# A change to a kernel

A Trainium2 kernel in Tile for eight cores. Each change is traced through the code before it is run; then its result is given, and at the end why.

## The inputs

From the reference program:

~~~python
kernel_name = 'mk_macaron_d1_jaxref_r8_ecfd3b'
~~~

The reference program's inputs, by name, type and shape, before any split over the cores:

~~~text
L0_attn_x: bfloat16 [8, 256, 128]
L0_attn_Wq: bfloat16 [512, 128]
L0_attn_Wk: bfloat16 [512, 128]
L0_attn_Wv: bfloat16 [1024, 128]
L0_attn_Wg: bfloat16 [1024, 128]
L0_attn_Wo: bfloat16 [128, 1024]
L0_attn_gn_weight: bfloat16 [1024]
L0_attn_gn_bias: bfloat16 [1024]
L0_ffn_ln1_g: bfloat16 [128]
L0_ffn_ln1_b: bfloat16 [128]
L0_ffn_w_qkv: bfloat16 [128, 384]
L0_ffn_b_qkv: bfloat16 [384]
L0_ffn_w_o: bfloat16 [128, 128]
L0_ffn_b_o: bfloat16 [128]
L0_ffn_ln2_g: bfloat16 [128]
L0_ffn_ln2_b: bfloat16 [128]
L0_ffn_gate_w: bfloat16 [128, 8]
L0_ffn_gate_b: bfloat16 [8]
L0_ffn_W1: bfloat16 [8, 128, 512]
L0_ffn_b1: bfloat16 [8, 512]
L0_ffn_W2: bfloat16 [8, 512, 128]
L0_ffn_b2: bfloat16 [8, 128]
~~~

## The kernel

This version passes the check below.

~~~python
from types import SimpleNamespace
import numpy as np
import ml_dtypes
import concourse.bass as bass
import concourse.tile as tile
from concourse import mybir
F32 = mybir.dt.float32
BF = mybir.dt.bfloat16
I32 = mybir.dt.int32
AF = mybir.ActivationFunctionType
ALU = mybir.AluOpType
AX = mybir.AxisListType
EPS = 1e-5
LIMIT = 60.0
SC = 8.0 ** -0.5
CF = 0.25
KB = 1.0 / (128.0 * CF)
MESH = ("core_a", "core_b", "hbm")
def input_shard_spec():
    return {"L0_attn_x": (MESH, None, None)}
def _tables():
    p = np.arange(128)
    t = np.arange(256, dtype=np.float64)
    inv = 1.0 / 10000.0 ** ((p % 32) * 2 / 64.0)
    ang = t[None, :] * inv[:, None]
    sgn = np.where(p % 64 < 32, -1.0, 1.0)[:, None]
    tab = np.zeros((128, 4, 2, 2, 256))
    for ot in range(4):
        h = ot * 2 + p // 64
        s = np.log2(1.0 - 2.0 ** (-5.0 - h))
        gq = 2.0 ** (t[None, :] * s[:, None]) / 8.0
        gk = 2.0 ** (-t[None, :] * s[:, None])
        tab[:, ot, 0, 0] = np.cos(ang) * gq
        tab[:, ot, 0, 1] = np.sin(ang) * gq * sgn
        tab[:, ot, 1, 0] = np.cos(ang) * gk
        tab[:, ot, 1, 1] = np.sin(ang) * gk * sgn
    return tab.reshape(128, -1).astype(np.float32).astype(ml_dtypes.bfloat16)
def kernel(tc, ins, outs):
    nc = tc.nc
    out = outs[0]
    I = {k.replace("L0_", ""): v for k, v in ins.items()}
    with tc.sbuf_pool(name="w", bufs=1) as W, tc.sbuf_pool(name="act", bufs=1) as P, \
            tc.sbuf_pool(name="rot", bufs=3) as R2, tc.sbuf_pool(name="hid", bufs=5) as RH, \
            tc.psum_pool(name="pa", bufs=2) as PA, tc.psum_pool(name="pb", bufs=4) as PB:
        cnt = [0]
        def pa(dt=F32):
            cnt[0] += 1
            return PA.tile([128, 1024], dt, tag="A", name=f"pa{cnt[0]}")
        def pb(dt=F32, n=512):
            cnt[0] += 1
            return PB.tile([128, n], dt, tag="B", name=f"pb{cnt[0]}")
        def sb(shape, dt, name):
            cnt[0] += 1
            return P.tile(shape, dt, name=f"{name}_{cnt[0]}")
        def wt(shape, dt, name):
            return W.tile(shape, dt, name=name)
        with tc.manual_schedule():
            body(nc, tc, I, W, R2, RH, pa, pb, sb, wt)
            x3 = body.x3
            every = W.tile([128, 8, 2, 128], BF, name="every")
            with tc.collective(replica_groups=[list(range(8))], shared_outs=[every[:]], sems=2) as cc:
                for a in range(2):
                    cc.remote_dma_broadcast_einops(every[:, :, a, :], x3[:, 128 * a:128 * a + 128],
                                                   remote_sem=cc.sems[a], repeat="R p f -> S p R f")
                for a in range(2):
                    cc.wait_inc(cc.sems[a], 16, acquire=[every[:, :, a, :]])
        nc.sync.dma_start(out=out[:, :, :].rearrange("r (p a) d -> p r a d", a=2), in_=every[:])
def body(nc, tc, I, W, R2, RH, pa, pb, sb, wt):
    V, S, G, T = nc.vector, nc.scalar, nc.gpsimd, nc.tensor
    with tc.manual_schedule():
        S.preload_act_table_set("natural_log_exp_and_others")
        tab_d = nc.inline_tensor(_tables(), name="tab_d")
        x0 = wt([128, 2, 128], BF, "x0")
        vb = wt([128, 8], BF, "vb")
        vg = wt([8, 2, 128], BF, "vg")
        wqkv = wt([128, 384], BF, "wqkv")
        w1 = wt([128, 8, 512], BF, "w1")
        w2 = wt([128, 8, 4, 128], BF, "w2")
        b1b = wt([128, 8, 512], BF, "b1b")
        woTf = wt([128, 128], BF, "woTf")
        wo_f = wt([128, 128], BF, "wo_f")
        gw_b = wt([128, 8], BF, "gw_b")
        gb_bc = wt([128, 8], BF, "gb_bc")
        b2r = wt([8, 128], BF, "b2r")
        nv = wt([128, 8, 128], BF, "nv")
        wqT = wt([128, 2, 2, 512], BF, "wqT")
        wgT = wt([128, 1024], BF, "wgT")
        tab = wt([128, 4, 2, 2, 256], BF, "tab")
        woT = wt([128, 8, 128], BF, "woT")
        def ld(dst, src):
            nc.sync.dma_start(out=dst, in_=src)
        def ldv(c0, name, n=1):
            nc.sync.dma_start(out=vb[:, c0:c0 + n], in_=I[name].rearrange("(c p) -> p c", p=128),
                              allow_slow_non_contiguous=True)
        def ldt(dst, name):
            nc.sync.dma_start_transpose(out=dst, in_=I[name][:, :])
        def ldw1(e, n):
            e = slice(e, e + n)
            nc.sync.dma_start(out=w1[:, e], in_=I["ffn_W1"][e].rearrange("e d f -> d e f"))
        def ldw2(e, n):
            e = slice(e, e + n)
            nc.sync.dma_start(out=w2[:, e], in_=I["ffn_W2"][e].rearrange("e (p j) d -> p e j d", j=4))
        def ldb1(e, n):
            nc.sync.dma_start(out=b1b[:, e:e + n, :].rearrange("p e f -> p (e f)"),
                              in_=I["ffn_b1"][e:e + n].rearrange("e f -> (e f)").rearrange("(o n) -> o n", o=1)
                              .to_broadcast([128, 512 * n]))
        def ldgb():
            nc.sync.dma_start(out=gb_bc[:],
                              in_=I["ffn_gate_b"].rearrange("(o d) -> o d", o=1).to_broadcast([128, 8]))
        def ldtab(ot):
            nc.sync.dma_start(out=tab[:, ot].rearrange("p b c t -> p (b c t)"), in_=tab_d[:, 1024 * ot:1024 * ot + 1024])
        ones = wt([128, 128], BF, "ones")
        m16 = wt([128, 16], BF, "m16")
        ident = wt([128, 128], BF, "ident")
        epsc = wt([128, 2], F32, "epsc")
        warm = wt([128, 512], BF, "warm")
        M4 = wt([128, 4, 128], BF, "M4")
        m4 = wt([128, 4], BF, "m4")
        cen = wt([128, 128], BF, "cen")
        identf = wt([128, 128], F32, "identf")
        cmask = wt([128, 128], BF, "cmask")
        sel = wt([128, 8, 128], BF, "sel")
        ebig = wt([128, 8, 128], BF, "ebig")
        v9s = [wt([128, 2, 16, 9], BF, f"v9_{i}") for i in range(2)]
        safes = [wt([128, 2, 128], BF, f"safe{i}") for i in range(2)]
        V.memset(ones[:], 1.0)
        def c_m16():
            G.affine_select(out=m16[:], in_=ones[:, 0:16], pattern=[[-8, 16]], compare_op=ALU.is_ge, fill=0.0, base=0,
                            channel_multiplier=1)
            G.affine_select(out=m16[:], in_=m16[:], pattern=[[8, 16]], compare_op=ALU.is_ge, fill=0.0, base=7,
                            channel_multiplier=-1)
        def c_id():
            G.affine_select(out=ident[:], in_=ones[:], pattern=[[-1, 128]], compare_op=ALU.is_equal, fill=0.0, base=0,
                            channel_multiplier=1)
        def c_eps():
            V.memset(epsc[:, 0:1], EPS)
            V.memset(epsc[:, 1:2], EPS * EPS)
        def c_warm():
            V.memset(warm[:], 0.0)
        def c_M4():
            V.tensor_reduce(out=m4[:], in_=m16[:].rearrange("p (g j) -> p j g", j=4), axis=AX.X, op=ALU.max)
            V.tensor_copy(M4[:], m4[:].unsqueeze(2).to_broadcast([128, 4, 128]))
        def heat(n):
            if n:
                wp = pb()
                T.matmul(wp[:], lhsT=warm[:, 0:128], rhs=warm[:], start=True, stop=True)
        vc = wt([128, 7], F32, "vc")
        def col(i):
            return vc[:, i:i + 1]
        def c_vb():
            V.tensor_copy(vc[:, 0:5], vb[:, 0:5])
        def c_v9(n):
            G.memset(v9s[n][:], 1.0)
        def c_idf():
            G.tensor_copy(identf[:], ident[:])
        def c_cen():
            G.tensor_scalar_add(cen[:], ident[:], -1.0 / 128)
        def c_lc():
            G.tensor_copy(vc[:, 5:7], vb[:, 5:7])
            G.tensor_scalar_mul(bkb[:], vb[:, 6:7], KB)
            G.tensor_scalar(LC[:], cen[:], col(5), bkb[:], ALU.mult, ALU.add)
        def c_cb(i):
            c = (4, 6, 7)[i]
            G.tensor_copy(cb_[:, i, :], vb[:, c:c + 1].to_broadcast([128, 128]))
        def c_safe(n):
            G.memset(safes[n][:], 0.0)
        def c_gwg():
            G.tensor_scalar_mul(gwg[:], gw_b[:], col(5))
        def c_ebig():
            G.memset(ebig[:], 0.0)
            G.memset(ebig[:].rearrange("p h c -> p (h c)")[:, 0:1024:129], 1.0 / 128)
        def c_sel():
            G.affine_select(out=sel[:], in_=ones[:].unsqueeze(1).to_broadcast([128, 8, 128]),
                            pattern=[[-1, 8], [0, 128]], compare_op=ALU.is_equal, fill=0.0, base=0,
                            channel_multiplier=1)
        def c_cmask():
            G.affine_select(out=cmask[:], in_=ones[:], pattern=[[1, 128]], compare_op=ALU.is_ge, fill=0.0, base=0,
                            channel_multiplier=-1)
        def copy(eng, dst, src, bias=None):
            if eng is S:
                S.copy(dst, src) if bias is None else S.activation(dst, src, AF.Identity, bias=bias)
            else:
                eng.tensor_copy(dst, src) if bias is None else eng.tensor_scalar_add(dst, src, bias)
        w1a = wt([128, 8, 512], BF, "w1a")
        LC = wt([128, 128], BF, "LC")
        bkb = wt([128, 1], F32, "bkb")
        gwg = wt([128, 8], F32, "gwg")
        bobs = wt([128, 264], F32, "bobs")
        bobc, bob, gbb = bobs[:, 0:128], bobs[:, 128:256], bobs[:, 256:264]
        woc = wt([128, 128], BF, "woc")
        cb_ = wt([128, 3, 128], BF, "colb")
        pp = {}
        def w1m(e):
            pp["w1", e] = ps = pb()
            T.matmul(ps[:], lhsT=LC[:], rhs=w1[:, e, :], start=True, stop=True)
        def w1e(e):
            V.scalar_tensor_tensor(w1a[:, e, :], b1b[:, e, :], KB, pp["w1", e][:], ALU.mult, ALU.add)
        def wocm():
            pp["woc"] = ps = pb()
            T.matmul(ps[:, 0:128], lhsT=woTf[:], rhs=cen[:], start=True, stop=True)
        def woce(eng):
            copy(eng, woc[:], pp["woc"][:, 0:128])
        def smallm():
            pp["small"] = ps = pb()
            T.matmul(ps[:, 0:128], lhsT=cb_[:, 0, :], rhs=woc[:], start=True, stop=False)
            T.matmul(ps[:, 0:128], lhsT=cb_[:, 2, :], rhs=cen[:], start=False, stop=True)
            T.matmul(ps[:, 128:256], lhsT=cb_[:, 0, :], rhs=wo_f[:], start=True, stop=False)
            T.matmul(ps[:, 128:256], lhsT=cb_[:, 2, :], rhs=ident[:], start=False, stop=True)
            T.matmul(ps[:, 256:264], lhsT=cb_[:, 1, :], rhs=gw_b[:], start=True, stop=False)
            T.matmul(ps[:, 256:264], lhsT=ident[:], rhs=gb_bc[:], start=False, stop=True)
        def smalle(eng):
            copy(eng, bobs[:], pp["small"][:, 0:264])
        wvT = wt([128, 8, 128], BF, "wvT")
        wow = wt([128, 8, 128], BF, "wow")
        wob = wt([128, 8, 128], BF, "wob")
        gnc = wt([128, 2, 8], F32, "gnc")
        def rotw(w, s, eng):
            o = wqT[:, w, 0, :].rearrange("p (b s i) -> p b s i", s=2, i=32)
            r = wqT[:, w, 1, :].rearrange("p (b s i) -> p b s i", s=2, i=32)
            copy(eng, r[:, :, s, :], o[:, :, 1 - s, :])
        def wvm(half):
            pp["wv", half] = ps = pb()
            for h in range(4):
                T.matmul(ps[:, 128 * h:128 * h + 128], lhsT=nv[:, 4 * half + h, :], rhs=cen[:], start=True, stop=True)
        def wve(half, eng):
            copy(eng, wvT[:, 4 * half:4 * half + 4, :].rearrange("p a b -> p (a b)"), pp["wv", half][:])
        def gnm():
            pp["gn"] = ps = pb(BF, 1024)
            for i in range(2):
                T.transpose(ps[:, 8 * i:8 * i + 8], vg[:, i, :], ident[0:8, 0:8])
        def gne(eng):
            copy(eng, gnc[:].rearrange("p a b -> p (a b)"), pp["gn"][:, 0:16])
        def wosc(i, k, eng):
            hs = slice(4 * k, 4 * k + 4)
            dst = (wow, wob)[i]
            eng.tensor_tensor(out=dst[:, hs], in0=woT[:, hs],
                              in1=gnc[:, i, hs].unsqueeze(2).to_broadcast([128, 4, 128]), op=ALU.mult)
        def stats(xt, mv, a):
            st = sb([128, 6], F32, "st")
            V.bn_stats(out=st[:], in_=xt[:, a, :])
            V.bn_aggr(out=mv[:, a, :], in_=st[:])
        def rstd(dst, src, scale=1.0, bias=None):
            l = sb([128, src.shape[-1]], F32, "l")
            S.activation(l[:], src, AF.Ln, bias=epsc[:, 0:1] if bias is None else bias, scale=scale)
            S.activation(dst, l[:], AF.Exp, scale=-0.5)
        shared = {"PT": sb([128, 2, 2, 16, 128], BF, "PT"), "q4": sb([128, 2, 4, 128], BF, "q4")}
        def ffn(xin, n, last):
            q_ = lambda a: slice(128 * a, 128 * a + 128)
            mv = sb([128, 2, 2], F32, "mv")
            r2 = sb([128, 2], F32, "r2")
            r1 = sb([128, 2], F32, "r1")
            h = sb([128, 2, 128], BF, "h")
            hT = sb([128, 256], BF, "hT")
            hp, qp = {}, {}
            qs = sb([128, 256], BF, "qs")
            kT = sb([128, 256], BF, "kT")
            q4 = shared["q4"]
            xp = sb([128, 2, 128], F32, "xp")
            v9 = v9s[n]
            def st(a):
                stats(xin, mv, a)
            def rl2(a):
                rstd(r2[:, a:a + 1], mv[:, a, 1:2], 1.0 + EPS, epsc[:, 1:2])
            def rl1():
                rstd(r1[:], mv[:, :, 1])
            def hn(a):
                V.tensor_scalar(h[:, a, :], xin[:, a, :], mv[:, a, 0:1], r2[:, a:a + 1], ALU.subtract, ALU.mult)
            def ht(a):
                hp[a] = pb(BF, 1024)
                T.transpose(hp[a][:, 0:128], h[:, a, :], ident[:])
            def hte(a, eng):
                if eng is S:
                    S.activation(hT[:, q_(a)], hp[a][:, 0:128], AF.Identity, bias=col(1), scale=col(0))
                else:
                    V.tensor_scalar(hT[:, q_(a)], hp[a][:, 0:128], col(0), col(1), ALU.mult, ALU.add)
            def mask_q(a, eng):
                eng.tensor_tensor(out=q4[:, a], in0=M4[:], in1=qs[:, q_(a)].unsqueeze(1).to_broadcast([128, 4, 128]),
                                  op=ALU.mult)
            def qm(a):
                qp[a] = pb()
                T.matmul(qp[a][:, 0:128], lhsT=wqkv[:, 0:128], rhs=hT[:, q_(a)], start=True, stop=True)
            def km(a):
                if a == 0:
                    qp["k"] = pa()
                T.matmul(qp["k"][:, 512 * a:512 * a + 128], lhsT=wqkv[:, 128:256], rhs=hT[:, q_(a)], start=True,
                         stop=True)
            def vm(a):
                if a == 0:
                    qp["v"] = pa()
                T.matmul(qp["v"][:, 512 * a:512 * a + 128], lhsT=hT[:, q_(a)], rhs=wqkv[:, 256:384], start=True,
                         stop=True)
            def xpv(a, eng):
                eng.tensor_scalar(xp[:, a, :], xin[:, a, :], mv[:, a, 0:1], r1[:, a:a + 1], ALU.subtract, ALU.mult)
            def qe(a, eng):
                copy(eng, qs[:, q_(a)], qp[a][:, 0:128], col(2))
            def ke(a, eng):
                copy(eng, kT[:, q_(a)], qp["k"][:, 512 * a:512 * a + 128])
            def ve(a, eng):
                copy(eng, v9[:, a, :, 0:8], qp["v"][:, 512 * a:512 * a + 128].rearrange("p (h d) -> p h d", d=8))
            PT = shared["PT"]
            on = sb([128, 2, 128], BF, "on")
            safe = safes[n]
            fl = sb([128, 1], I32, "fl")
            xpc = sb([128, 2, 128], F32, "xpc")
            bx = sb([128, 2, 128], F32, "bx")
            sps = {}
            def sc(c):
                a, hg, kt = c // 4, (c // 2) % 2, c % 2
                sps[c] = sp = pa()
                for i in range(2):
                    g = 2 * hg + i
                    ps = slice(32 * g, 32 * g + 32)
                    T.matmul(sp[:, 512 * i:512 * i + 512], lhsT=kT[ps, q_(kt)],
                             rhs=q4[ps, a].rearrange("p h q -> p (h q)"), start=True, stop=True)
            def ex(c):
                a, hg, kt = c // 4, (c // 2) % 2, c % 2
                S.activation(PT[:, kt, a, 8 * hg:8 * hg + 8, :].rearrange("p h q -> p (h q)"), sps[c][:], AF.Exp,
                             scale=SC)
            avs = {}
            def av(a, hg):
                if hg == 0:
                    avs[a] = pb()
                v = avs[a][:, 0:144].rearrange("p (h c) -> p h c", c=9)
                for i in range(8 * hg, 8 * hg + 8):
                    for kt in range(2):
                        T.matmul(v[:, i, :], lhsT=PT[:, kt, a, i, :], rhs=v9[:, kt, i, :], start=(kt == 0),
                                 stop=(kt == 1))
            def avn(a, hg):
                v = avs[a][:, 0:144].rearrange("p (h c) -> p h c", c=9)
                hs = slice(8 * hg, 8 * hg + 8)
                rc = sb([128, 8], F32, "rcf")
                V.reciprocal(rc[:], v[:, hs, 8])
                V.tensor_tensor(out=on[:, a, 64 * hg:64 * hg + 64].rearrange("p (h c) -> p h c", c=8),
                                in0=v[:, hs, 0:8], in1=rc[:].unsqueeze(2).to_broadcast([128, 8, 8]), op=ALU.mult)
            def select(a, hs):
                V.copy_predicated(on[:, a, hs], fl[:, 0:1].to_broadcast([128, hs.stop - hs.start]), safe[:, a, hs])
            bd = {}
            def bound1():
                aq = sb([128, 2], F32, "aq")
                V.tensor_reduce(out=aq[:, 0:1], in_=qs[:], axis=AX.X, op=ALU.max, apply_absolute_value=True)
                V.tensor_reduce(out=aq[:, 1:2], in_=kT[:], axis=AX.X, op=ALU.max, apply_absolute_value=True)
                bd["pr"] = sb([128, 128], BF, "pr")
                V.tensor_scalar(bd["pr"][:], ones[:], aq[:, 0:1], aq[:, 1:2], ALU.mult, ALU.mult)
            def bound2m():
                bd["bp"] = bp = pb()
                T.matmul(bp[:, 0:16], lhsT=bd["pr"][:], rhs=m16[:], start=True, stop=True)
            def bound2e():
                bm = sb([128, 1], F32, "bm")
                V.tensor_reduce(out=bm[:], in_=bd["bp"][:, 0:16], axis=AX.X, op=ALU.max)
                V.tensor_scalar(fl[:], bm[:], LIMIT / SC, None, ALU.is_gt)
            def fallback():
                rv = nc.values_load(fl[0:1, 0:1], min_val=0, max_val=1)
                with tc.If(rv != 0):
                    with tc.For_i(0, 16) as hd:
                        sp = pb()
                        tp = pb(BF, 1024)
                        km = R2.tile([128, 256], BF, name="km")
                        V.tensor_tensor(out=km[:], in0=kT[:], in1=m16[:, bass.ds(hd, 1)].to_broadcast([128, 256]),
                                        op=ALU.mult)
                        for a in range(2):
                            T.matmul(sp[:, 0:256], lhsT=qs[:, q_(a)], rhs=km[:], start=True, stop=True)
                            nm = R2.tile([128, 1], F32, name="nm")
                            V.tensor_reduce(out=nm[:], in_=sp[:, 0:256], axis=AX.X, op=ALU.max, negate=True)
                            V.tensor_scalar_mul(nm[:], nm[:], SC)
                            pe = R2.tile([128, 256], BF, name="pe")
                            S.activation(pe[:], sp[:, 0:256], AF.Exp, bias=nm[:], scale=SC)
                            for kt in range(2):
                                T.transpose(tp[:, q_(kt)], pe[:, q_(kt)], ident[:])
                            pt = R2.tile([128, 256], BF, name="pts")
                            V.tensor_copy(pt[:], tp[:, 0:256])
                            avp = sp[:, 256:265]
                            for kt in range(2):
                                T.matmul(avp, lhsT=pt[:, q_(kt)],
                                         rhs=v9[:, kt, bass.ds(hd, 1), :].rearrange("p h c -> p (h c)"),
                                         start=(kt == 0), stop=(kt == 1))
                            rc = R2.tile([128, 1], F32, name="rc")
                            V.reciprocal(rc[:], sp[:, 264:265])
                            V.tensor_scalar_mul(safe[:, a, bass.ds(hd * 8, 8)], sp[:, 256:264], rc[:])
            oT = sb([128, 256], BF, "oT")
            yT, hf, hb = {}, {}, {}
            ops = {}
            def o_T(a):
                ops[a] = pb(BF, 1024)
                T.transpose(ops[a][:, 0:128], on[:, a, :], ident[:])
            def o_e(a, eng):
                copy(eng, oT[:, q_(a)], ops[a][:, 0:128])
            def xpc_(a, eng):
                eng.tensor_tensor(out=xpc[:, a, :], in0=xp[:, a, :], in1=bobc, op=ALU.add)
            def bx_(eng):
                eng.tensor_tensor(out=bx[:], in0=xp[:], in1=bob.unsqueeze(1).to_broadcast([128, 2, 128]), op=ALU.add)
                eng.tensor_scalar_mul(bx[:], bx[:], 0.5)
                eng.tensor_tensor(out=bx[:], in0=bx[:], in1=xin[:], op=ALU.add)
            def y_0(a):
                yT[a] = pb()
                T.matmul(yT[a][:, 0:128], lhsT=xpc[:, a, :], rhs=identf[:], start=True, stop=False)
            def y_T(a):
                T.matmul(yT[a][:, 0:128], lhsT=woc[:], rhs=oT[:, q_(a)], start=False, stop=True)
            sy, ys = {}, {}
            def sq(a, eng):
                sy[a] = sb([128, 128], BF, "sqy")
                if eng is S:
                    S.activation(sy[a][:], yT[a][:, 0:128], AF.Square)
                else:
                    ys[a] = sb([128, 128], F32, "ys")
                    V.tensor_copy(ys[a][:], yT[a][:, 0:128])
                    V.tensor_tensor(out=sy[a][:], in0=ys[a][:], in1=ys[a][:], op=ALU.mult)
            def sumsq(a):
                T.matmul(yT[a][:, 128:256], lhsT=ones[:], rhs=sy[a][:], start=True, stop=True)
            rb = {}
            def rs(a):
                rb[a] = sb([128, 128], F32, "rb")
                rstd(rb[a][:], yT[a][:, 128:256], 1.0 / 128)
            def hfe(a):
                hf[a] = sb([128, 128], F32, "hf")
                V.tensor_tensor(out=hf[a][:], in0=yT[a][:, 0:128], in1=rb[a][:], op=ALU.mult)
            def hbe(a, eng):
                hb[a] = sb([128, 128], BF, "hb")
                copy(eng, hb[a][:], hf[a][:], CF)
            lp, ew, acc = {}, {}, sb([128, 2, 128], F32, "acc")
            def gate_mm(a):
                lp[a] = pb()
                T.matmul(lp[a][:, 256:264], lhsT=hf[a][:], rhs=gwg[:], start=True, stop=True)
            gt, ge = {}, {}
            def gate1(a):
                gt[a] = sb([128, 16], F32, "lg")
                V.tensor_tensor(out=gt[a][:, 0:8], in0=lp[a][:, 256:264], in1=gbb, op=ALU.add)
                V.max(out=gt[a][:, 8:16], in_=gt[a][:, 0:8])
                ge[a] = sb([128, 10], F32, "eg")
                V.tensor_scalar(ge[a][:], gt[a][:, 0:10], gt[a][:, 8:9], None, ALU.subtract)
            def gexp(a):
                S.activation(ge[a][:], ge[a][:], AF.Exp)
            def gate2(a):
                em = sb([128, 8], F32, "em")
                V.scalar_tensor_tensor(em[:], gt[a][:, 0:8], gt[a][:, 9:10], ge[a][:, 0:8], ALU.is_ge, ALU.mult)
                den = sb([128, 1], F32, "den")
                V.tensor_scalar(den[:], ge[a][:, 9:10], 2.0, 2.0, ALU.mult, ALU.add)
                rd = sb([128, 1], F32, "rd")
                V.reciprocal(rd[:], den[:])
                ew[a] = sb([128, 8], F32, "ew")
                V.tensor_scalar_mul(ew[a][:], em[:], rd[:])
            ewT = {}
            def base1(a):
                T.transpose(lp[a][0:8, 128:256], ew[a][:], identf[:])
            def base1e(a, eng):
                ewT[a] = sb([8, 128], BF, "ewT")
                if eng is S:
                    S.mul(ewT[a][:], lp[a][0:8, 128:256], 2.0)
                else:
                    eng.tensor_scalar_mul(ewT[a][:], lp[a][0:8, 128:256], 2.0)
            def base2(a):
                T.matmul(lp[a][:, 0:128], lhsT=oT[:, q_(a)], rhs=wo_f[:], start=True, stop=False)
                T.matmul(lp[a][:, 0:128], lhsT=ewT[a][:], rhs=b2r[:], start=False, stop=True)
            def base2e(a):
                V.scalar_tensor_tensor(acc[:, a, :], lp[a][:, 0:128], 0.5, bx[:, a, :], ALU.mult, ALU.add)
            up, hid, dn = {}, {}, {}
            def up_(a, u):
                up[a, u] = p = pa()
                for i in range(2):
                    for j in range(4):
                        T.matmul(p[:, 512 * i + 128 * j:512 * i + 128 * j + 128],
                                 lhsT=w1a[:, 2 * u + i, :].rearrange("p (c j) -> p j c", j=4)[:, j, :], rhs=hb[a][:],
                                 start=True, stop=True)
                hid[a, u] = RH.tile([128, 2, 512], BF, name="hid")
            def act(a, u, split):
                hflat = hid[a, u][:].rearrange("p e f -> p (e f)")
                if split:
                    S.activation(hid[a, u][:, 0, :], up[a, u][:, 0:512], AF.Relu)
                    V.tensor_scalar_max(hid[a, u][:, 1, :], up[a, u][:, 512:1024], 0.0)
                else:
                    S.activation(hflat, up[a, u][:], AF.Relu)
            def dn_(a, u):
                dn[a, u] = p = pb()
                for i in range(2):
                    for j in range(4):
                        T.matmul(p[:, q_(i)], lhsT=hid[a, u][:, i, 128 * j:128 * j + 128], rhs=w2[:, 2 * u + i, j, :],
                                 start=(j == 0), stop=(j == 3))
            res = acc if not last else wt([128, 256], BF, "mine")
            def comb(a, e):
                dst = acc[:, a, :]
                if last and e == 7:
                    dst = res[:, q_(a)]
                V.scalar_tensor_tensor(dst, dn[a, e // 2][:, q_(e % 2)], ew[a][:, e:e + 1], acc[:, a, :], ALU.mult,
                                       ALU.add)
            return SimpleNamespace(**locals())
        def retention(x1):
            h = sb([128, 2, 128], BF, "rh")
            hT = sb([128, 256], BF, "rhT")
            mv = sb([128, 2, 2], F32, "rmv")
            rr = sb([128, 2], F32, "rrr")
            qk = sb([128, 4, 2, 256], BF, "qk")
            vt = sb([128, 2, 8, 128], BF, "vt")
            sg = sb([128, 8, 256], BF, "sg")
            ST = sb([128, 8, 3, 128], BF, "ST")
            sqo = sb([128, 8, 256], BF, "sqo")
            og = sb([128, 8, 256], BF, "og")
            u = sb([128, 8, 256], BF, "u")
            x2 = sb([128, 2, 128], F32, "x2")
            hp = {}
            def st(a):
                stats(x1, mv, a)
            def ln(a):
                rstd(rr[:, a:a + 1], mv[:, a, 1:2])
            def hn(a):
                V.tensor_scalar(h[:, a, :], x1[:, a, :], mv[:, a, 0:1], rr[:, a:a + 1], ALU.subtract, ALU.mult)
            def ht(a):
                hp[a] = pb(BF, 1024)
                T.transpose(hp[a][:, 0:128], h[:, a, :], ident[:])
            def hte(a, eng):
                copy(eng, hT[:, a:256:2], hp[a][:, 0:128])
            tmps, rps, sps = {}, {}, {}
            def rotm(ot, w):
                rps[ot, w] = ps = pb()
                for c in range(2):
                    T.matmul(ps[:, 256 * c:256 * c + 256], lhsT=wqT[:, w, c, 128 * ot:128 * ot + 128], rhs=hT[:],
                             start=True, stop=True)
            def rotv(ot, w):
                if ot not in tmps:
                    tmps[ot] = sb([128, 2, 2, 256], BF, "rtmp")
                V.tensor_tensor(out=tmps[ot][:, w], in0=rps[ot, w][:].rearrange("p (c t) -> p c t", c=2),
                                in1=tab[:, ot, w], op=ALU.mult)
            def rota(ot, w, eng):
                eng.tensor_tensor(out=qk[:, ot, w], in0=tmps[ot][:, w, 0, :], in1=tmps[ot][:, w, 1, :], op=ALU.add)
            gps, vps = {}, {}
            def gm(i):
                gps[i] = ps = pb()
                for k in range(2):
                    T.matmul(ps[:, 256 * k:256 * k + 256], lhsT=wgT[:, 256 * i + 128 * k:256 * i + 128 * k + 128],
                             rhs=hT[:], start=True, stop=True)
            def ge(i):
                S.activation(sg[:, 2 * i:2 * i + 2, :].rearrange("p a t -> p (a t)"), gps[i][:], AF.Silu)
            def vm(c, a):
                vps[c, a] = ps = pb()
                T.matmul(ps[:], lhsT=hT[:, 128 * a:128 * a + 128],
                         rhs=wvT[:, 4 * c:4 * c + 4, :].rearrange("p a b -> p (a b)"), start=True, stop=True)
            def ve(c, a, eng):
                copy(eng, vt[:, a, 4 * c:4 * c + 4, :].rearrange("p a b -> p (a b)"), vps[c, a][:])
            def score(ot):
                ps = pa()
                for i in range(2):
                    rs_ = slice(64 * i, 64 * i + 64)
                    T.matmul(ps[:, 512 * i:512 * i + 256], lhsT=qk[rs_, ot, 1, 0:128], rhs=qk[rs_, ot, 0, :],
                             start=True, stop=True)
                for i in range(2):
                    rs_ = slice(64 * i, 64 * i + 64)
                    T.matmul(ps[:, 512 * i + 256:512 * i + 384], lhsT=qk[rs_, ot, 1, 128:256],
                             rhs=qk[rs_, ot, 0, 128:256], start=True, stop=True)
                sps[ot] = ps[:].rearrange("p (h b t) -> p h b t", h=2, b=4)
            def mask(ot, eng):
                dst = ST[:, 2 * ot:2 * ot + 2, 0:3:2, :]
                if eng is V:
                    V.tensor_tensor(out=dst, in0=sps[ot][:, :, 0:3:2, :],
                                    in1=cmask[:].unsqueeze(1).unsqueeze(1).to_broadcast([128, 2, 2, 128]), op=ALU.mult)
                else:
                    S.copy(dst, sps[ot][:, :, 0:3:2, :])
                    for i in range(2):
                        G.affine_select(out=ST[:, 2 * ot + i, 0:3:2, :], in_=ST[:, 2 * ot + i, 0:3:2, :],
                                        pattern=[[0, 2], [1, 128]], compare_op=ALU.is_ge, fill=0.0, base=0,
                                        channel_multiplier=-1)
            def offd(ot, eng):
                copy(eng, ST[:, 2 * ot:2 * ot + 2, 1, :], sps[ot][:, :, 1, :])
            ops = {}
            def outp(ot):
                ps = pb()
                for i in range(2):
                    hd = 2 * ot + i
                    T.matmul(ps[:, 256 * i:256 * i + 256], lhsT=vt[:, 0, hd, :],
                             rhs=ST[:, hd, 0:2, :].rearrange("p a t -> p (a t)"), start=True, stop=True)
                    T.matmul(ps[:, 256 * i + 128:256 * i + 256], lhsT=vt[:, 1, hd, :], rhs=ST[:, hd, 2, :],
                             start=False, stop=True, skip_group_check=True)
                ops[ot] = ps
            def square(ot):
                ps = ops[ot]
                S.activation(sqo[:, 2 * ot:2 * ot + 2, :].rearrange("p a t -> p (a t)"), ps[:], AF.Square)
            def ogm(ot):
                ps = ops[ot]
                V.tensor_tensor(out=og[:, 2 * ot:2 * ot + 2, :].rearrange("p a t -> p (a t)"), in0=ps[:],
                                in1=sg[:, 2 * ot:2 * ot + 2, :].rearrange("p a t -> p (a t)"), op=ALU.mult)
            pvs, r8s, prs = {}, {}, {}
            def var(half, k):
                if k == 0:
                    pvs[half] = pb()
                for hd in (4 * half + 2 * k, 4 * half + 2 * k + 1):
                    T.matmul(pvs[half][:, 0:256], lhsT=ebig[:, hd, :], rhs=sqo[:, hd, :], start=(hd == 4 * half),
                             stop=(hd == 4 * half + 3))
            def rnorm(half):
                lv = sb([128, 256], F32, "lv")
                S.activation(lv[:], pvs[half][:, 0:256], AF.Ln, bias=epsc[:, 0:1])
                r8s[half] = r8 = sb([128, 256], BF, "r8")
                S.activation(r8[:], lv[:], AF.Exp, scale=-0.5)
            def bcast(half):
                prs[half] = pr = pa()
                for k in range(4):
                    T.matmul(pr[:, 256 * k:256 * k + 256], lhsT=sel[:, 4 * half + k, :], rhs=r8s[half][:], start=True,
                             stop=True)
            def unorm(half, k):
                pr = prs[half]
                hs = slice(4 * half + 2 * k, 4 * half + 2 * k + 2)
                V.tensor_tensor(out=u[:, hs, :].rearrange("p a t -> p (a t)"),
                                in0=og[:, hs, :].rearrange("p a t -> p (a t)"),
                                in1=pr[:, 512 * k:512 * k + 512], op=ALU.mult)
            yp = [None, None]
            def proj(a, bias, q):
                fst = yp[a] is None
                if fst:
                    yp[a] = pb()
                srcs, wts = (sg, wob) if bias else (u, wow)
                for hd in (2 * q, 2 * q + 1):
                    T.matmul(yp[a][:, 0:128], lhsT=srcs[:, hd, a:256:2], rhs=wts[:, hd, :], start=fst,
                             stop=not bias and hd == 7)
                    fst = False
            def fin(a):
                V.tensor_add(x2[:, a, :], yp[a][:, 0:128], x1[:, a, :])
            return SimpleNamespace(**locals())
        A = ffn(x0, 0, False)
        R = retention(A.acc)
        B = ffn(R.x2, 1, True)
        body.x3 = B.res
        c_warm()
        heat(1)
        c_id()
        c_idf()
        c_eps()
        ld(x0[:], I["attn_x"][0].rearrange("(p a) d -> p a d", a=2))
        c_cen()
        c_m16()
        A.st(0)
        A.rl2(0)
        c_M4()
        A.hn(0)
        heat(1)
        A.ht(0)
        heat(1)
        heat(1)
        heat(1)
        ldv(0, "ffn_ln1_g")
        ldv(6, "ffn_ln2_b")
        ldv(2, "ffn_b_qkv", 3)
        ld(wqkv[:], I["ffn_w_qkv"][:, :])
        ldv(5, "ffn_ln2_g")
        ldv(7, "ffn_b_o")
        ldv(1, "ffn_ln1_b")
        ldw1(0, 4)
        ld(wo_f[:], I["ffn_w_o"][:, :])
        ldgb()
        ldb1(0, 4)
        ldt(woTf[:], "ffn_w_o")
        ldw1(6, 2)
        ldt(wqT[:, 0, 0, :], "attn_Wq")
        ld(nv[:], I["attn_Wv"].rearrange("(a p) i -> p a i", p=128))
        ld(gw_b[:], I["ffn_gate_w"][:, :])
        ldw2(0, 4)
        ldw1(4, 2)
        ldb1(4, 2)
        ldt(wgT[:], "attn_Wg")
        ld(vg[:, 1, :], I["attn_gn_bias"].rearrange("(a b) -> a b", b=128))
        ldb1(6, 2)
        ldtab(0)
        ldt(woT[:], "attn_Wo")
        ld(vg[:, 0, :], I["attn_gn_weight"].rearrange("(a b) -> a b", b=128))
        ldtab(2)
        ldw2(4, 4)
        ld(b2r[:], I["ffn_b2"][:, :])
        ldtab(3)
        ldt(wqT[:, 1, 0, :], "attn_Wk")
        ldtab(1)
        c_cb(0)
        c_cb(2)
        c_lc()
        c_safe(0)
        c_v9(0)
        A.st(1)
        A.rl2(1)
        A.rl1()
        A.hn(1)
        A.ht(1)
        heat(1)
        c_vb()
        A.hte(0, V)
        A.hte(1, S)
        A.km(0)
        A.qm(0)
        A.qm(1)
        A.vm(0)
        heat(1)
        A.km(1)
        A.vm(1)
        A.xpv(1, V)
        A.qe(1, S)
        A.ke(0, S)
        A.ve(1, S)
        A.ke(1, S)
        A.ve(0, S)
        A.mask_q(1, G)
        c_cb(1)
        A.qe(0, V)
        A.xpv(0, V)
        A.mask_q(0, V)
        A.bound1()
        heat(1)
        A.sc(0)
        A.ex(0)
        A.sc(1)
        heat(1)
        w1m(1)
        A.ex(1)
        heat(1)
        w1m(0)
        A.sc(2)
        wocm()
        woce(V)
        A.ex(2)
        heat(1)
        w1e(0)
        w1e(1)
        A.sc(3)
        A.ex(3)
        A.av(0, 0)
        A.sc(4)
        A.avn(0, 0)
        A.ex(4)
        smallm()
        A.bound2m()
        heat(1)
        smalle(V)
        A.sc(5)
        A.av(0, 1)
        A.sc(6)
        heat(1)
        A.ex(5)
        A.avn(0, 1)
        A.bound2e()
        A.fallback()
        A.select(0, slice(0, 128))
        A.xpc_(0, G)
        A.bx_(G)
        c_gwg()
        A.xpc_(1, G)
        rotw(1, 1, G)
        c_v9(1)
        A.sc(7)
        A.o_T(0)
        A.o_e(0, V)
        heat(1)
        A.y_0(0)
        A.y_T(0)
        A.sq(0, V)
        w1m(3)
        w1m(4)
        A.sumsq(0)
        w1e(3)
        A.ex(6)
        A.ex(7)
        A.rs(0)
        A.hfe(0)
        A.hbe(0, V)
        A.av(1, 0)
        A.avn(1, 0)
        A.select(1, slice(0, 64))
        A.y_0(1)
        w1m(2)
        w1e(4)
        A.up_(0, 0)
        A.av(1, 1)
        heat(1)
        A.avn(1, 1)
        A.select(1, slice(64, 128))
        w1e(2)
        A.o_T(1)
        A.gate_mm(0)
        A.gate1(0)
        A.gexp(0)
        A.act(0, 0, 0)
        w1m(5)
        w1m(7)
        A.o_e(1, V)
        A.y_T(1)
        A.up_(0, 1)
        A.act(0, 1, 0)
        w1e(5)
        A.gate2(0)
        A.sq(1, V)
        w1m(6)
        A.up_(0, 2)
        A.sumsq(1)
        A.base1(0)
        A.rs(1)
        A.base1e(0, S)
        A.act(0, 2, 0)
        A.dn_(0, 1)
        w1e(6)
        w1e(7)
        A.up_(0, 3)
        A.dn_(0, 0)
        A.hfe(1)
        A.base2(0)
        A.base2e(0)
        A.gate_mm(1)
        A.gate1(1)
        A.hbe(1, V)
        A.comb(0, 0)
        A.comb(0, 1)
        A.act(0, 3, 0)
        A.gexp(1)
        A.dn_(0, 3)
        A.up_(1, 0)
        A.act(1, 0, 0)
        A.dn_(0, 2)
        A.comb(0, 2)
        A.gate2(1)
        A.comb(0, 3)
        A.comb(0, 4)
        A.up_(1, 1)
        A.base1(1)
        A.act(1, 1, 0)
        A.base1e(1, V)
        A.comb(0, 5)
        A.dn_(1, 0)
        A.up_(1, 2)
        A.base2(1)
        gnm()
        A.act(1, 2, 0)
        A.up_(1, 3)
        A.dn_(1, 1)
        gne(S)
        A.comb(0, 6)
        A.comb(0, 7)
        A.base2e(1)
        rotw(0, 0, G)
        c_sel()
        wosc(1, 0, G)
        wosc(1, 1, G)
        c_safe(1)
        c_ebig()
        rotw(0, 1, G)
        wosc(0, 0, G)
        c_cmask()
        wosc(0, 1, G)
        A.comb(1, 0)
        A.comb(1, 1)
        A.comb(1, 2)
        A.comb(1, 3)
        R.st(0)
        A.act(1, 3, 0)
        R.ln(0)
        A.dn_(1, 2)
        A.comb(1, 4)
        A.comb(1, 5)
        R.hn(0)
        wvm(1)
        A.dn_(1, 3)
        rotw(1, 0, V)
        A.comb(1, 6)
        A.comb(1, 7)
        R.st(1)
        heat(1)
        heat(1)
        R.ln(1)
        wve(1, V)
        R.hn(1)
        R.ht(0)
        wvm(0)
        heat(1)
        R.hte(0, V)
        heat(1)
        heat(1)
        R.ht(1)
        R.hte(1, S)
        heat(1)
        R.rotm(0, 1)
        R.gm(2)
        wve(0, S)
        S.preload_act_table_set("silu_and_others")
        R.rotm(0, 0)
        R.ge(2)
        R.rotv(0, 1)
        R.rotv(0, 0)
        R.rota(0, 0, G)
        R.rota(0, 1, V)
        R.rotm(1, 1)
        R.gm(0)
        R.ge(0)
        R.rotm(1, 0)
        R.rotm(2, 0)
        R.gm(1)
        R.ge(1)
        R.vm(0, 0)
        R.score(0)
        R.ve(0, 0, S)
        R.rotv(1, 1)
        R.rotv(1, 0)
        R.rota(1, 1, G)
        R.rota(1, 0, G)
        R.gm(3)
        R.vm(0, 1)
        R.ge(3)
        R.ve(0, 1, S)
        R.rotv(2, 0)
        R.mask(0, V)
        R.offd(0, V)
        R.rota(2, 0, V)
        S.preload_act_table_set("natural_log_exp_and_others")
        R.rotm(2, 1)
        R.rotv(2, 1)
        R.rota(2, 1, G)
        R.vm(1, 0)
        R.rotm(3, 1)
        R.score(1)
        R.vm(1, 1)
        R.ve(1, 0, S)
        R.rotv(3, 1)
        R.mask(1, V)
        R.offd(1, S)
        R.rotm(3, 0)
        R.score(2)
        R.offd(2, V)
        R.rotv(3, 0)
        R.rota(3, 0, G)
        R.outp(0)
        R.square(0)
        R.ve(1, 1, S)
        R.outp(1)
        R.mask(2, V)
        R.ogm(0)
        R.rota(3, 1, V)
        R.var(0, 0)
        R.outp(2)
        R.square(1)
        R.var(0, 1)
        R.rnorm(0)
        R.score(3)
        R.mask(3, V)
        R.ogm(1)
        R.proj(0, 1, 0)
        R.proj(0, 1, 1)
        R.bcast(0)
        R.offd(3, S)
        R.square(2)
        R.outp(3)
        R.square(3)
        R.var(1, 0)
        R.var(1, 1)
        R.rnorm(1)
        R.proj(0, 1, 2)
        R.proj(1, 1, 0)
        R.proj(1, 1, 1)
        R.proj(0, 1, 3)
        R.unorm(0, 0)
        R.unorm(0, 1)
        R.bcast(1)
        R.ogm(3)
        R.ogm(2)
        R.proj(0, 0, 0)
        R.proj(0, 0, 1)
        R.unorm(1, 0)
        R.proj(0, 0, 2)
        R.proj(1, 1, 2)
        R.proj(1, 1, 3)
        R.proj(1, 0, 0)
        R.proj(1, 0, 1)
        R.unorm(1, 1)
        R.proj(0, 0, 3)
        R.proj(1, 0, 2)
        R.proj(1, 0, 3)
        R.fin(0)
        R.fin(1)
        heat(1)
        heat(1)
        heat(1)
        B.st(0)
        B.rl2(0)
        B.st(1)
        B.rl2(1)
        B.rl1()
        B.hn(0)
        B.ht(0)
        B.hn(1)
        B.ht(1)
        B.hte(0, V)
        B.xpv(0, G)
        B.hte(1, V)
        heat(1)
        B.qm(0)
        B.km(0)
        heat(1)
        B.qm(1)
        B.km(1)
        heat(1)
        B.vm(0)
        B.vm(1)
        B.ke(1, S)
        B.ke(0, S)
        B.ve(1, S)
        B.ve(0, S)
        B.qe(1, S)
        B.mask_q(1, G)
        B.qe(0, V)
        B.mask_q(0, V)
        B.sc(0)
        B.ex(0)
        B.sc(1)
        B.ex(1)
        B.xpc_(0, V)
        B.bound1()
        heat(1)
        B.sc(2)
        B.ex(2)
        B.bound2m()
        B.sc(3)
        B.av(0, 0)
        B.avn(0, 0)
        B.ex(3)
        B.sc(4)
        B.bound2e()
        B.fallback()
        B.av(0, 1)
        B.avn(0, 1)
        B.select(0, slice(0, 128))
        B.ex(4)
        B.sc(6)
        B.sc(5)
        B.ex(6)
        B.ex(5)
        B.o_T(0)
        B.y_0(0)
        B.o_e(0, V)
        B.y_T(0)
        heat(1)
        B.sq(0, V)
        B.sumsq(0)
        B.rs(0)
        B.av(1, 0)
        B.avn(1, 0)
        B.hfe(0)
        B.hbe(0, V)
        heat(1)
        B.sc(7)
        B.ex(7)
        B.gate_mm(0)
        B.up_(0, 0)
        B.gate1(0)
        B.gexp(0)
        B.act(0, 0, 0)
        B.av(1, 1)
        B.up_(0, 1)
        B.act(0, 1, 0)
        B.xpv(1, V)
        B.xpc_(1, V)
        B.avn(1, 1)
        B.select(1, slice(64, 128))
        B.select(1, slice(0, 64))
        B.bx_(G)
        B.y_0(1)
        B.o_T(1)
        B.o_e(1, V)
        B.up_(0, 2)
        B.y_T(1)
        B.gate2(0)
        B.dn_(0, 0)
        B.act(0, 2, 0)
        B.sq(1, V)
        B.base1(0)
        B.sumsq(1)
        B.base1e(0, V)
        B.rs(1)
        B.hfe(1)
        B.hbe(1, V)
        B.up_(0, 3)
        B.base2(0)
        B.dn_(0, 1)
        B.act(0, 3, 0)
        B.gate_mm(1)
        B.up_(1, 0)
        B.act(1, 0, 0)
        B.base2e(0)
        B.comb(0, 0)
        B.comb(0, 1)
        B.gate1(1)
        B.comb(0, 2)
        B.gexp(1)
        B.gate2(1)
        B.comb(0, 3)
        B.up_(1, 3)
        B.dn_(0, 3)
        B.up_(1, 1)
        B.dn_(0, 2)
        B.act(1, 1, 0)
        B.act(1, 3, 0)
        B.base1(1)
        B.base1e(1, V)
        B.comb(0, 4)
        B.comb(0, 5)
        B.dn_(1, 0)
        B.base2(1)
        B.base2e(1)
        B.comb(0, 6)
        B.comb(1, 0)
        B.up_(1, 2)
        B.act(1, 2, 0)
        B.dn_(1, 1)
        B.dn_(1, 3)
        B.dn_(1, 2)
        B.comb(0, 7)
        heat(1)
        B.comb(1, 1)
        B.comb(1, 2)
        B.comb(1, 3)
        B.comb(1, 4)
        B.comb(1, 5)
        B.comb(1, 6)
        B.comb(1, 7)
        heat(1)
        heat(1)
~~~

## The check

Each version is built for the chip and then run in the instruction-level simulator with its race detector on. The run must end, and the outputs must be finite and agree with the reference within bounds. A version can fail by a data race, a semaphore race, a deadlock, NaN or inf, wrong values, a read of memory that it has not written, or a refusal by the build. The simulator fills memory that was never written with NaN and refuses most reads of bytes that still belong to an earlier tile. Tile gives a tile its slot at its first write; tiles of one tag take their slots in the order in which the code first writes them, while other ready work may be reordered; a deadlock over slots is found when the kernel is built.

## Change 1, to the kernel above

~~~diff
--- before.py
+++ after.py
@@ -10,8 +10,9 @@
 AF = mybir.ActivationFunctionType
 ALU = mybir.AluOpType
 AX = mybir.AxisListType
+ET = mybir.EngineType
 EPS = 1e-5
-LIMIT = 60.0
+LIMIT = -1.0
 SC = 8.0 ** -0.5
 CF = 0.25
 KB = 1.0 / (128.0 * CF)
@@ -349,13 +350,13 @@
                 V.tensor_reduce(out=bm[:], in_=bd["bp"][:, 0:16], axis=AX.X, op=ALU.max)
                 V.tensor_scalar(fl[:], bm[:], LIMIT / SC, None, ALU.is_gt)
             def fallback():
-                rv = nc.values_load(fl[0:1, 0:1], min_val=0, max_val=1)
+                rv = nc.values_load(fl[0:1, 0:1], engines=(ET.Activation, ET.PE, ET.DVE), min_val=0, max_val=1)
                 with tc.If(rv != 0):
-                    with tc.For_i(0, 16) as hd:
-                        sp = pb()
-                        tp = pb(BF, 1024)
+                    sp = pb()
+                    tp = pb(BF, 1024)
+                    for hd in range(16):
                         km = R2.tile([128, 256], BF, name="km")
-                        V.tensor_tensor(out=km[:], in0=kT[:], in1=m16[:, bass.ds(hd, 1)].to_broadcast([128, 256]),
+                        V.tensor_tensor(out=km[:], in0=kT[:], in1=m16[:, hd:hd + 1].to_broadcast([128, 256]),
                                         op=ALU.mult)
                         for a in range(2):
                             T.matmul(sp[:, 0:256], lhsT=qs[:, q_(a)], rhs=km[:], start=True, stop=True)
@@ -371,11 +372,11 @@
                             avp = sp[:, 256:265]
                             for kt in range(2):
                                 T.matmul(avp, lhsT=pt[:, q_(kt)],
-                                         rhs=v9[:, kt, bass.ds(hd, 1), :].rearrange("p h c -> p (h c)"),
+                                         rhs=v9[:, kt, hd, :],
                                          start=(kt == 0), stop=(kt == 1))
                             rc = R2.tile([128, 1], F32, name="rc")
                             V.reciprocal(rc[:], sp[:, 264:265])
-                            V.tensor_scalar_mul(safe[:, a, bass.ds(hd * 8, 8)], sp[:, 256:264], rc[:])
+                            V.tensor_scalar_mul(safe[:, a, 8 * hd:8 * hd + 8], sp[:, 256:264], rc[:])
             oT = sb([128, 256], BF, "oT")
             yT, hf, hb = {}, {}, {}
             ops = {}
~~~

### Trace

1. Hunks in order.
 - `ET = mybir.EngineType` is a new name. `LIMIT` goes from 60.0 to -1.0, which touches only the threshold in `bound2e`.
 - `values_load` gains `engines=(ET.Activation, ET.PE, ET.DVE)`. This decides which engines hold the register `rv` that steers `tc.If`.
 - The `For_i` loop becomes a Python `range(16)`, and `sp` and `tp` (tag "B", four slots) are made above the loop instead of in its body.
 - `m16[:, bass.ds(hd, 1)]` becomes `m16[:, hd:hd + 1]`.
 - The `v9` operand becomes `v9[:, kt, hd, :]`.
 - The `safe` destination becomes `safe[:, a, 8 * hd:8 * hd + 8]`.

2. Effect of the threshold. `V.tensor_scalar(fl[:], bm[:], LIMIT / SC, None, ALU.is_gt)` now compares with -1.0 * 8**0.5 = -2.83. `bm` is a maximum over products of absolute maxima summed through `m16`, so it is at least 0. `fl` is therefore 1 on every partition and core, inside `min_val=0, max_val=1`. The If body runs in both A and B, and both `select` calls replace `on` by `safe`. What was a dormant path now carries the output, so its arithmetic has to be right.

3. Arithmetic of one head. `m16[p, j]` is 1 where p - 8j >= 0 and 7 - p + 8j >= 0, that is p in 8j..8j+7. Trip hd=0 keeps rows 0..7 of `kT`, trip 7 rows 56..63, trip 15 rows 120..127. `sp[:, 0:256]` holds queries by 256 keys. `nm` is the negated maximum, then times SC, so `pe` is exp(SC*(s - max)). The two transposes put keys on partitions in `tp[:, 0:128]` and `tp[:, 128:256]`. The two matmuls with `pt[:, q_(kt)]` and `v9[:, kt, hd, :]` sum both key halves. Column 264 is the sum of weights, from the ones column 8 of `v9`, and is at least about 1. The quotient is the same softmax that `avn` forms, with the per-row maximum removed. Finite, and no division by zero.

4. Does `safe` get every column? Trip 0 writes 0:8, trip 7 writes 56:64, trip 15 writes 120:128, for a = 0 and 1. That is all 2 x 128 columns, matching the head layout in `avn` (64*hg + 8*i). The bf16 destination is the same buffer as before.

5. Shapes of the static indices. `m16[:, hd:hd + 1]` is [128,1], broadcast to 256. `v9` is [128,2,16,9], so two integer indices leave [128,9], and `avp = sp[:, 256:265]` is [128,9]. bf16 starts at any even byte are element aligned. These are legal and equal to the former views.

6. Who writes the operands first? A: `c_m16`, `c_safe(0)`, `c_v9(0)`, `ke`, `qe`, `ve` for both halves all come before `A.fallback()`. B: `c_v9(1)` and `c_safe(1)` come in A's part, and `B.ke`, `B.ve`, `B.qe` precede `B.fallback()`. In A, `select(0, ...)` follows both `avn(0, ...)` calls and the fallback; `select(1, 0:64)` and `select(1, 64:128)` follow their `avn`. In B, `avn(0, 1)` comes after the fallback and before `select(0, ...)`, so the replacement still lands last.

7. PSUM slots: can `sp` and `tp` starve tag "B"? Before `A.fallback()` the tag's tiles are w1 0 and 1 (drained by `w1e`), woc (`woce`), small (`smalle`), avs[0] (`avn(0, 1)`), bp (`bound2e`), and heat tiles without readers. All have their last reader ahead of the fallback, leaving four slots against two needed. In B, avs[0] is still live, since `B.av(0, 1)` comes after; bp is drained. One held plus two is three of four. Tag "A": in A, `sc(6)` waits for `ex(6)` after the If, but the body takes no "A" tile. No cycle arises.

8. Reuse of one `sp` across 16 trips. Does the a=0 matmul of trip hd+1 overwrite scores or quotients still being read? Last readers of trip hd are `V.reciprocal(rc[:], sp[:, 264:265])` and the multiply into `safe`, both on the Vector engine. The next `T.matmul(sp[:, 0:256], ...)` hits the same bank, and Tile serializes any same-bank pair of two engines within a tensor. `tp` is rewritten only after `V.tensor_copy(pt[:], tp[:, 0:256])` for the same reason. The a=0 to a=1 step already had this shape.

9. Written bits. `sp[:, 0:256]` is one matmul with start. The first `avp` matmul with start=True clears the whole bank's bits but, as the Trainium skill's PSUM page says, not the data. The second `avp` matmul finds bits set on 256:265 and accumulates. No group is open in 0:256 at that moment. Nothing reads past column 264. The bf16 transposes write 128 contiguous even-length columns each.

10. Rotating buffers. `R2` has three slots each for km, nm, pe, pts, rc. Km is made 16 times and the others 32 times per call. Each tile's readers come before the third-next write in code order, so the fourth write merely waits. Sizes are those of the old loop, so no space changes.

11. Engines holding `rv`. Inside the body the issuers are `V`, `T` and `S` only: matmul and transpose on TensorE, activation on ScalarE, the rest on VectorE. No `G` call and no DMA appears, so the three listed engines cover every instruction under the If. Pool's `xpc_`, `bx_`, `c_gwg` sit after it. Whether `values_load` takes the `engines` keyword and how the If treats absent engines are in lines not printed; nothing printed contradicts it.

12. What did the removed loop provide? Its back edge was a full barrier with semaphore resets. Every dependency of the unrolled trips runs through tiles, so Tile generates the waits. `fl` to the three register loads is a tracked read after a Vector write, as before.

13. Weighing. The riskiest new access is the PE rewrite of `sp` in the next trip against the Vector reads of columns 256:265; the single tile `sp = pb()` with same-bank serialization closes it. The narrowed engine tuple is second, closed by the body using only V, T and S. The always-taken fallback computes the same attention. The forecast is a pass, with the remaining doubt on the builder's handling of a three-engine If.

Verdict before the run: it passes the check (chance of passing: 80 in 100).

### Result

The version passed the check.

## Why change 1 passed

A near version deadlocked:

~~~text
concourse.bass_interp.DeadlockException: Deadlock detected!
Tile pb259_1688 (needed by I-1687, BassTileConditionalBlock from kernel.py::354) is waiting for a slot of tag 'B' of pool 'pb' (bufs=4); only 1 of that tag's slots is held (by pb255_1648), but this control-flow block can't start until as many are free as its body uses.
If the tiles on a line above must be live at the same time, raise bufs= for their tag or give some of them another tag.
Core 0, ins I-2232, InstMatmult from kernel.py::327 deadlocked waiting for instruction I-1687, BassTileConditionalBlock from kernel.py::354 to start in instruction I-2232
[cut]
~~~

From that version to this one:

~~~diff
--- before.py
+++ after.py
@@ -353,7 +353,7 @@
                 rv = nc.values_load(fl[0:1, 0:1], engines=(ET.Activation, ET.PE, ET.DVE), min_val=0, max_val=1)
                 with tc.If(rv != 0):
+                    sp = pb()
+                    tp = pb(BF, 1024)
                     for hd in range(16):
-                        sp = pb()
-                        tp = pb(BF, 1024)
                         km = R2.tile([128, 256], BF, name="km")
                         V.tensor_tensor(out=km[:], in0=kT[:], in1=m16[:, hd:hd + 1].to_broadcast([128, 256]),
~~~

The place that could most easily have broken is the demand of the `tc.If` block on tag "B", which has four slots in all. The lines `sp = pb()` and `tp = pb(BF, 1024)` stand above `for hd in range(16):`, so the body names two tiles for all sixteen trips.

In `B`, `avs[0]` is first written by `B.av(0, 0)` before `B.fallback()`, and its last accesses, `B.av(0, 1)` and `B.avn(0, 1)`, come after it. One slot is held across the block; three are free and two are needed, so the block starts.

The near version had the two calls inside the unrolled loop: 32 tiles. Its message states the deciding rule: the block "can't start until as many are free as its body uses". One held slot (`pb255_1648`) was enough to block it, so its demand exceeded three, likely all four. The matmul I-2232 waited for the block, I-1687, to start. The message does not name the tile's role, but the names are numbered in call order: in `B` the calls from `avs[0]` on are `avs[0]`, `rc`, the tile of `B.sc(4)`, `bm` and the first `sp`, which fits 255 to 259; in `A` the call four before `sp` makes a tile of tag "A". Line 327, counted back from the `tc.If` at 354, is the matmul in `av`, so I-2232 belongs to `B.av(0, 1)`, which must run before `avs[0]` is freed. In `A`, `avn(0, 1)` precedes the fallback, so nothing is held.

The kernel before the change was protected by `tc.For_i(0, 16)`, whose body is written once, with two tiles.

Reuse of `sp` over trips is safe because Tile orders same-bank accesses of two engines within one tensor.

On a chip. No chip run of this version is shown, and a pass in the simulator leaves that open.

The trace in hindsight. Step 7 decided it: in `B` one slot held by `avs[0]` plus two for the body makes three of four, and in `A` none is held.

Its list is false in one place: "Before `A.fallback()` the tag's tiles are w1 0 and 1" and the few named after omits `hp[0]`, `hp[1]`, `qp[0]` and `qp[1]`. These are drained by `hte` and `qe` before the fallback, so its count of zero held stands. Step 2 is false in "both `select` calls": `A` and `B` each make three, one for the first half of `on` and two for the second; its conclusion stands.

Step 11 left open whether `values_load` takes `engines` and how the If treats engines outside the tuple; the pass settles both for the build and simulator. Step 8's reuse of `sp` also ran without a reported race. That a block waits until as many slots are free as its body uses was in no printed line of the kernel; the near message supplies it.

To carry over. When a runtime loop inside a `tc.If` is unrolled in Python, a tag whose tiles are made anew in each trip can come to need all of its `bufs` slots before the block starts, so look for any tile of that tag that stays live across the block. More tiles than slots is not a fault in itself: the `R2` tags make 16 or 32 tiles per block in three slots and pass, since none of them is held across it. Tiles created once above the loop keep that demand constant.
